# A change to a kernel

A Trainium2 kernel in Tile for eight cores. Each change is traced through the code before it is run; then its result is given, and at the end why.

## The inputs

From the reference program:

~~~python
kernel_name = 'mk_xattn_ffn_d1_seqx_r4_3c2c3c'
~~~

The reference program's inputs, by name, type and shape, before any split over the cores:

~~~text
x: bfloat16 [16, 256, 256]
ctx_1024: bfloat16 [16, 256, 256]
L0_xattn_ifgate_w: bfloat16 [16, 768]
L0_xattn_ifgate_b: bfloat16 [16]
L0_xattn_outnorm_w: bfloat16 [256]
L0_ffn_w1_w: bfloat16 [1024, 256]
L0_ffn_w1_s: bfloat16 [1024]
L0_ffn_w2_w: bfloat16 [1024, 256]
L0_ffn_w2_s: bfloat16 [1024]
L0_ffn_h1_w: bfloat16 [1024, 1024]
L0_ffn_h1_s: bfloat16 [1024]
L0_ffn_h2_w: bfloat16 [1024, 1024]
L0_ffn_h2_s: bfloat16 [1024]
L0_ffn_w3_w: bfloat16 [256, 1024]
L0_ffn_w3_s: bfloat16 [256]
~~~

## The kernel

This version passes the check below. Parts that the changes do not touch are left out, as marked.

~~~python
import ml_dtypes
import numpy as np
import concourse.bass as bass
import concourse.tile as tile
from concourse import mybir
from concourse.replica_groups import get_cc_xor_peer_info
BF = mybir.dt.bfloat16
F32 = mybir.dt.float32
I32 = mybir.dt.int32
AF = mybir.ActivationFunctionType
ALU = mybir.AluOpType
AX = mybir.AxisListType
CORES = ("core_a", "core_b", "hbm")
GROUPS = [list(range(8))]
def input_shard_spec():
    return {
        "x": (CORES, None, None),
        "ctx_1024": (CORES, None, None),
        "L0_ffn_w1_w": (CORES, None),
        "L0_ffn_w2_w": (CORES, None),
        "L0_ffn_h1_w": (CORES, None),
        "L0_ffn_h2_w": (CORES, None),
# ... lines 23 to 30 stand in the diff
    diag = (k[:, None] // 32 == (np.arange(132) // 33)[None, :]).astype(np.float32)
    sel = -((k[:, None] % 32 == np.arange(16)[None, :]) & (k[:, None] < 80)).astype(np.float32)
    return np.concatenate([sel, diag], axis=1).astype(ml_dtypes.bfloat16)
def kernel(tc, ins, outs):
    nc = tc.nc
    out = outs[0]
    x, ctx = ins["x"], ins["ctx_1024"]
    V, S, G, T = nc.vector, nc.scalar, nc.gpsimd, nc.tensor
    LN_SC = float(-0.5 * np.log(32.0))
    with (
        tc.tile_pool(name="sb", bufs=1) as sb,
        tc.tile_pool(name="wk", bufs=2) as wk,
        tc.tile_pool(name="psd", bufs=4, space=bass.MemoryType.PSUM) as psd,
        tc.tile_pool(name="psg", bufs=1, space=bass.MemoryType.PSUM) as psg,
        tc.tile_pool(name="psm", bufs=3, space=bass.MemoryType.PSUM) as psm,
    ):
        def mbank(shape, dt=F32):
            return psm.tile(shape, dt, name="mb", tag="mb")
        def dbank(shape, dt=F32):
            return psd.tile(shape, dt, name="db", tag="db")
        ctl = nc.inline_tensor(_consts(), name="ctl")
        x_sb = sb.tile([128, 4, 256], BF, name="x_sb")
        ctx_sb = sb.tile([128, 4, 256], BF, name="ctx_sb")
        cl = sb.tile([128, 148], BF, name="cl")
        gw = sb.tile([16, 768], BF, name="gw")
        gbias = sb.tile([128, 16], BF, name="gbias")
        w12n = sb.tile([128, 2, 256], BF, name="w12n")
# ... lines 58 to 84 stand in the diff
            G.affine_select(out=t[:], in_=t[:], pattern=[[step, 128]], compare_op=cmp, fill=off, base=base, channel_multiplier=mult)
            return t[:]
        ident = affine("ident", BF, 1.0, 0.0, -1, 1, 0, ALU.is_equal)
        maskn = affine("maskn", BF, 0.0, -30000.0, 1, -1, 0, ALU.is_ge)
        upper = affine("upper", F32, 1.0, 0.0, 1, -1, 0, ALU.is_ge)
        identf = affine("identf", F32, 1.0, 0.0, -1, 1, 0, ALU.is_equal)
        last = affine("last", F32, 1.0, 0.0, 0, 1, -127, ALU.is_equal)
        def const(name, shape, dt, value):
            t = sb.tile(shape, dt, name=name)
            V.memset(t[:], value)
            return t
        onesb = const("onesb", [128, 128], BF, 1.0)
        eps5 = const("eps5", [128, 1], F32, 1e-5)
        zero1 = const("zero1", [128, 1], F32, 0.0)
        mhalf = const("mhalf", [128, 8], F32, -0.5)
        neg15 = const("neg15", [128, 1], F32, -15.0)
        lnsc = const("lnsc", [128, 1], F32, LN_SC)
        onesf = const("onesf", [128, 128], F32, 1.0)
        ninf = const("ninf", [16, 256], F32, -3.0e38)
        a3 = const("a3", [128, 2, 80], BF, 0.0)
        mS = const("mS", [128, 256], BF, 0.0)
        aS = const("aS", [128, 256], BF, 0.0)
        nident = sb.tile([128, 128], BF, name="nident")
        V.tensor_scalar(out=nident[:], in0=ident, scalar1=-1.0, scalar2=None, op0=ALU.mult)
        vaug = sb.tile([128, 4, 8, 33], BF, name="vaug")
        V.memset(vaug[:, :, :, 32:33], 1.0)
        w12mine = sb.tile([128, 4, 128], BF, name="w12mine")
        h1mine = sb.tile([128, 8, 128], BF, name="h1mine")
        h2mine = sb.tile([128, 8 * 128 + 256], BF, name="h2mine")
        w12all = sb.tile([128, 8, 4, 128], BF, name="w12all")
        h1all = sb.tile([128, 8, 8, 128], BF, name="h1all")
        h2all = sb.tile([128, 8, 8 * 128 + 256], BF, name="h2all")
# ... lines 117 to 119 left out
        with (
            tc.collective(
                replica_groups=GROUPS, shared_outs=[w12all[:], h1all[:], h2all[:], stage[:]], sems=7
            ) as cc,
        ):
            sems = cc.sems
            ms = tc.manual_schedule(engines={E.PE, E.Activation, E.DVE, E.Pool})
            ms.__enter__()
            def exchange(k, dst, src, pattern):
                inc = cc.remote_dma_broadcast_einops(dst, src, remote_sem=sems[k], repeat=pattern)
                cc.wait_inc(sems[k], inc, acquire=[dst])
            order = [(0, 0), (0, 1), (1, 0), (1, 1)]
            xT = sb.tile([128, 2, 512], BF, name="xT")
            kT = sb.tile([128, 2, 512], BF, name="kT")
            gwT = sb.tile([128, 6, 16], BF, name="gwT")
            st = sb.tile([128, 4, 6], F32, name="st")
            mv = sb.tile([128, 4, 2], F32, name="mv")
# ... lines 137 to 146 stand in the diff
                remask(dps[b, i], warm)
            def remask(dp, warm=True):
                T.matmul(out=dp, lhsT=ident, rhs=maskn.unsqueeze(1).unsqueeze(1).to_broadcast([128, 2, 2, 128]), start=True, stop=warm)
            wbs = [mbank([128, 512])]
            def warm(n):
# ... lines 152 to 170 stand in the diff
            for g in range(2):
                pk = mbank([128, 512], BF) if g == 0 else dbank([128, 512], BF)
                for t in range(4):
                    T.transpose(out=pk[:, t * 128 : t * 128 + 128], in_=ctx_sb[:, t, g * 128 : g * 128 + 128], identity=ident)
                if g:
                    V.tensor_copy(out=kT[:, g, :], in_=pk[:])
                else:
                    S.copy(out=kT[:, g, :], in_=pk[:])
            S.activation(out=rs[:], in_=mv[:, :, 1], func=AF.Ln, bias=eps5[:])
            S.activation(out=rs[:], in_=rs[:], func=AF.Exp, scale=-0.5)
            gx = mbank([128, 5, 16])
            for c in range(2):
                T.matmul(out=gx[:, 4, :], lhsT=onesb[:], rhs=gwT[:, c, :], start=c == 0, stop=c == 1)
            for jb, (j, b) in enumerate(order):
                tok = (b * 2 + j) * 128
                for c in range(2):
                    T.matmul(out=gx[:, jb, :], lhsT=xT[:, c, tok : tok + 128], rhs=gwT[:, c, :], start=c == 0, stop=c == 1)
            gk = mbank([128, 4, 16])
            for jb, (j, b) in enumerate(order):
                tok = (b * 2 + j) * 128
                for n, c in enumerate((2, 4, 3, 5)):
                    T.matmul(out=gk[:, jb, :], lhsT=kT[:, c % 2, tok : tok + 128], rhs=gwT[:, c, :], start=n == 0, stop=n == 3)
            gs = sb.tile([128, 4, 16], F32, name="gs")
            pkb = sb.tile([128, 4, 16], F32, name="pkb")
            q_sb = sb.tile([128, 4, 256], BF, name="q_sb")
            def qnorm(t):
                jb = 2 * (t % 2) + t // 2
                V.tensor_scalar(out=q_sb[:, t, :], in0=x_sb[:, t, :], scalar1=mv[:, jb, 0:1], scalar2=rs[:, jb : jb + 1],
# ... lines 199 to 208 stand in the diff
            fu = sb.tile([128, 4, 8], F32, name="fu")
            S.activation(out=gs[:], in_=gs[:], func=AF.Exp, scale=2.0 / 15.0)
            S.activation(out=gs[:], in_=gs[:], func=AF.Ln, bias=1.0)
            S.activation(out=gr[:], in_=gs[:], func=AF.Exp, scale=-1.0)
            S.activation(out=fu[:], in_=gr[:, :, 8:16], func=AF.Exp, scale=30.0, bias=neg15[:])
            S.activation(out=fu[:], in_=fu[:], func=AF.Ln, bias=1.0)
            def apart(b, i, stop=False):
                for j in range(2):
                    T.matmul(out=dps[b, i][:, :, j, :], lhsT=aS[:, j * 128 : j * 128 + 128],
                             rhs=sel[:, 8 * b + i : 8 * b + i + 5 : 4, :], start=False, stop=stop and j == 1)
            def mpart(b, i, stop=False):
# ... lines 220 to 226 stand in the diff
                sl = slice(32 * i, 32 * i + 32)
                for g in range(2):
                    for j in range(2):
# ... lines 230 to 344 stand in the diff
            vws = []
            def stateweights(b):
                vw = wk.tile([128, 8, 33], BF, name="vw", tag="vw")
                G.tensor_tensor(out=vw[:], in0=vaug[:, 2 * b, :, :],
                                in1=ee[:, 8 * b : 8 * b + 8].unsqueeze(2).to_broadcast([128, 8, 33]), op=ALU.mult)
                vws.append(vw)
                G.tensor_tensor(out=qs[:, b, :].rearrange("p (h e) -> p h e", h=8), in0=q_sb[:, 2 * b + 1, :].rearrange("p (h e) -> p h e", h=8),
                                in1=ee[:, 16 + 8 * b : 24 + 8 * b].unsqueeze(2).to_broadcast([128, 8, 32]), op=ALU.mult)
            def qstrans(b):
# ... lines 354 to 376 stand in the diff
            xnT = sb.tile([128, 2, 512], BF, name="xnT")
# ... lines 378 to 396 stand in the diff
                for h in range(8):
# ... lines 398 to 413 stand in the diff
            def denom(t):
                b, j = divmod(t, 2)
                em = ee[:, 32 + 16 * j + 8 * b : 40 + 16 * j + 8 * b]
                dn = wk.tile([128, 8], F32, name="dn", tag="dn")
                V.scalar_tensor_tensor(out=dn[:], in0=num[:, t, :, 32], scalar=-1.0, in1=em, op0=ALU.mult, op1=ALU.max)
                dns[t] = dn
# ... lines 420 to 427 stand in the diff
                mss[t] = ms
            def fsum(t):
                ms = mss[t]
                f = wk.tile([128, 8], F32, name="f", tag="f")
                V.tensor_tensor(out=f[:], in0=ms[:], in1=dns[t][:], op=ALU.add)
                fs[t] = f
            def headnorm(t):
                f = fs[t]
                if t < 2:
                    S.activation(out=f[:], in_=f[:], func=AF.Ln, bias=zero1[:])
                    S.activation(out=f[:], in_=f[:], func=AF.Exp, scale=-0.5)
                else:
                    G.tensor_tensor(out=f[:], in0=f[:], in1=mhalf[:], op=ALU.pow)
            def heads(t):
                V.tensor_tensor(out=hh[:, t, :].rearrange("p (h e) -> p h e", h=8), in0=ng[:, t, :].rearrange("p (h e) -> p h e", h=8),
                                in1=fs[t][:].unsqueeze(2).to_broadcast([128, 8, 32]), op=ALU.mult)
            def addx(t):
                V.tensor_tensor(out=x1h[:, t, :], in0=hh[:, t, :], in1=x_sb[:, t, :], op=ALU.add)
            def stats(t):
                s2 = wk.tile([128, 6], F32, name="s2", tag="s2")
                V.bn_stats(out=s2[:], in_=x1h[:, t, :])
                s2s[t] = s2
            def aggr(t):
                m2 = wk.tile([128, 2], F32, name="m2", tag="m2")
                V.bn_aggr(out=m2[:], in_=s2s[t][:])
                r = wk.tile([128, 1], F32, name="r", tag="r")
                if t < 2:
                    S.activation(out=r[:], in_=m2[:, 1:2], func=AF.Ln, bias=eps5[:])
                    S.activation(out=r[:], in_=r[:], func=AF.Exp, scale=-0.5)
                else:
                    G.tensor_scalar(out=r[:], in0=m2[:, 1:2], scalar1=1e-5, scalar2=None, op0=ALU.add)
                    G.tensor_tensor(out=r[:], in0=r[:], in1=mhalf[:, 0:1], op=ALU.pow)
                m2s[t] = m2[:, 0:1]
                rss[t] = r[:]
            def residual(t0):
                heads(t0)
                addx(t0)
                heads(t0 + 1)
                stats(t0)
                addx(t0 + 1)
                aggr(t0)
                stats(t0 + 1)
                aggr(t0 + 1)
            def x1full(t):
                G.tensor_tensor(out=x1[:, t, :], in0=hh[:, t, :], in1=x_sb[:, t, :], op=ALU.add)
            pts = {}
            def xnorm(t):
                b, j = divmod(t, 2)
                V.tensor_scalar(out=xn[:, t, :], in0=x1h[:, t, :], scalar1=m2s[t],
                                scalar2=rss[t], op0=ALU.subtract, op1=ALU.mult)
                pt = mbank([128, 2, 128], BF) if t < 2 else dbank([128, 2, 128], BF)
                for g in range(2):
                    T.transpose(out=pt[:, g, :], in_=xn[:, t, g * 128 : g * 128 + 128], identity=ident)
                pts[t] = pt
            def xcopy(t):
                V.tensor_copy(out=xnT[:, :, t * 128 : t * 128 + 128], in_=pts[t][:])
            hA = sb.tile([128, 2, 8, 256], BF, name="hA")
            hB = sb.tile([128, 2, 8, 256], BF, name="hB")
            hC = sb.tile([128, 2, 8, 256], BF, name="hC")
# ... lines 487 to 525 stand in the diff
                return h2all[:, o, k * 128 : k * 128 + 128]
            def final_mm(t, z, ks):
                b, j = divmod(t, 2)
                for k in ks:
                    T.matmul(out=z[:], lhsT=hC[:, b, k, j * 128 : j * 128 + 128], rhs=h2all[:, k, 1024:1280], start=k == 0, stop=k == 7)
            def final(t, z):
                V.tensor_tensor(out=omine[:, t, :], in0=z[:], in1=x1[:, t, :], op=ALU.add)
            def hidden2_tile(j, p, split=False):
                z = dbank([128, 2, 128])
                for oi in range(2):
# ... lines 536 to 650 stand in the diff
            final_mm(2, zs[0], range(8))
            final(2, zs[0])
            hidden2_tile(1, 1)
            hidden2_tile(1, 2)
            hidden2_tile(1, 3, True)
            final_mm(3, zs[1], range(8))
            final(3, zs[1])
            ms.__exit__(None, None, None)
            for arm in tc.SwitchCoreId([E.Pool, E.SP]):
                rank = arm.logical % 8
                root = arm.logical - rank
                for t in range(4):
                    if rank:
                        peer = get_cc_xor_peer_info(arm.logical, rank, node_id_4=arm.node_id_4)
                        cc.remote_dma(stage[:, t, rank, :], omine[:, t, :], remote_sem=sems[3 + t], pid=peer.peer_pid,
                                      routing_id=peer.peer_routing_id, dma_engine_mask=peer.peer_dma_mask)
                    else:
# ... lines 668 to 674 left out
~~~

## The check

Each version is built for the chip and then run in the instruction-level simulator with its race detector on. The run must end, and the outputs must be finite and agree with the reference within bounds. A version can fail by a data race, a semaphore race, a deadlock, NaN or inf, wrong values, a read of memory that it has not written, or a refusal by the build. The simulator fills memory that was never written with NaN and refuses most reads of bytes that still belong to an earlier tile. Tile gives a tile its slot at its first write; tiles of one tag take their slots in the order in which the code first writes them, while other ready work may be reordered; a deadlock over slots is found when the kernel is built. The race detector takes semaphore waits and drains, with what follows from them, as order. Queue order serves between TensorE's matmuls and transposes, except in the row-tile case below; on another engine it does not order a compute instruction's write after an earlier compute instruction's read, whatever the distance. It also counts as data races, when nothing orders them, two engines on one PSUM bank and 32-partition quadrant, reads included; two matmuls from different row tiles of one tiling mode into one bank and quadrant; and two Pool instructions in which different Q7 cores both read or both write the same 16 partitions, the cores being counted from each operand's start partition. A wait on an engine's compute instruction covers its earlier compute instructions. Most reads of SBUF or PSUM bytes last written under another tensor's name are refused, padding included.

## Change 1, to the kernel above

~~~diff
--- before.py
+++ after.py
@@ -23,8 +23,6 @@
         "L0_ffn_w3_w": (None, CORES),
         "L0_ffn_w1_s": (CORES,),
         "L0_ffn_w2_s": (CORES,),
-        "L0_ffn_h1_s": (CORES,),
-        "L0_ffn_h2_s": (CORES,),
     }
 def _consts():
     k = np.arange(128)
@@ -58,27 +56,29 @@
         h1n = sb.tile([128, 1024], BF, name="h1n")
         h2n = sb.tile([128, 1024], BF, name="h2n")
         w3n = sb.tile([128, 2, 128], BF, name="w3n")
-        scb = sb.tile([128, 6], BF, name="scb")
+        scb = sb.tile([128, 4], BF, name="scb")
+        hs = sb.tile([16, 128], BF, name="hs")
         onw = sb.tile([128, 256], BF, name="onw")
         S.preload_act_table_set("natural_log_exp_and_others")
-        for b in range(2):
-            nc.sync.dma_start(out=x_sb[:, 2 * b : 2 * b + 2, :], in_=x[b].rearrange("(j p) d -> p j d", p=128))
+        nc.sync.dma_start(out=x_sb[:], in_=x.rearrange("b (j p) d -> p (b j) d", p=128))
         nc.sync.dma_start(out=gw[:], in_=ins["L0_xattn_ifgate_w"][:, :])
         nc.sync.dma_start(out=ctx_sb[:], in_=ctx.rearrange("b (j p) d -> p (b j) d", p=128))
         nc.sync.dma_start(out=cl[:], in_=ctl[:])
         nc.sync.dma_start(out=gbias[:], in_=ins["L0_xattn_ifgate_b"][None, :].to_broadcast([128, 16]))
         nc.sync.dma_start(out=w12n[:, 0, :], in_=ins["L0_ffn_w1_w"][:, :])
         nc.sync.dma_start(out=w12n[:, 1, :], in_=ins["L0_ffn_w2_w"][:, :])
-        for i, n in enumerate(("h1", "w1", "w2", "h2")):
+        for i, n in enumerate(("w1", "w2")):
             nc.sync.dma_start(out=scb[:, i : i + 1], in_=ins[f"L0_ffn_{n}_s"].rearrange("(p a) -> p a", a=1))
-            if i == 0:
-                nc.sync.dma_start(out=h1n[:], in_=ins["L0_ffn_h1_w"][:, :])
-        nc.sync.dma_start(out=scb[:, 4:6], in_=ins["L0_ffn_w3_s"].rearrange("(a p) -> p a", p=128))
+        nc.sync.dma_start(out=h1n[:], in_=ins["L0_ffn_h1_w"][:, :])
+        for i, n in enumerate(("h1", "h2")):
+            nc.sync.dma_start(out=hs[8 * i : 8 * i + 8, :], in_=ins[f"L0_ffn_{n}_s"].rearrange("(o p) -> o p", p=128))
+        nc.sync.dma_start(out=scb[:, 2:4], in_=ins["L0_ffn_w3_s"].rearrange("(a p) -> p a", p=128))
         nc.sync.dma_start(out=h2n[:], in_=ins["L0_ffn_h2_w"][:, :])
         nc.sync.dma_start(out=w3n[:], in_=ins["L0_ffn_w3_w"].rearrange("(a p) k -> p a k", p=128))
         nc.sync.dma_start(out=onw[:], in_=ins["L0_xattn_outnorm_w"][None, :].to_broadcast([128, 256]))
         diag = cl[:, 16:148]
-        sc = sb.tile([128, 6], F32, name="sc")
+        sc = sb.tile([128, 4], F32, name="sc")
+        hsT = sb.tile([128, 16], F32, name="hsT")
         def affine(name, dt, on, off, step, mult, base, cmp):
             t = sb.tile([128, 128], dt, name=name)
             G.memset(t[:], on)
@@ -137,10 +137,8 @@
             rs = sb.tile([128, 4], F32, name="rs")
             sel = sb.tile([128, 16, 128], BF, name="sel")
             G.tensor_copy(out=sel[:], in_=cl[:, 0:16].unsqueeze(2).to_broadcast([128, 16, 128]))
-            G.tensor_copy(out=sc[:, 0:1], in_=scb[:, 0:1])
-            G.tensor_scalar(out=h1n[:], in0=h1n[:], scalar1=sc[:, 0:1], scalar2=None, op0=ALU.mult)
+            G.tensor_copy(out=sc[:, 0:2], in_=scb[:, 0:2])
             G.tensor_copy(out=vaug[:, :, :, 0:32], in_=ctx_sb[:].rearrange("p t (h e) -> p t h e", h=8))
-            G.tensor_copy(out=sc[:, 3:6], in_=scb[:, 3:6])
             dps = {}
             def mask(b, i, warm=False):
                 dps[b, i] = dbank([128, 2, 2, 128])[:]
@@ -152,19 +150,16 @@
                 for _ in range(n):
                     T.matmul(out=wbs[-1][:], lhsT=onesb[:], rhs=onesb[:].unsqueeze(1).to_broadcast([128, 4, 128]), start=True, stop=True)
             warm(5)
-            pxs = [mbank([128, 512], BF), mbank([128, 512], BF)]
-            for b in range(2):
-                for g in range(2):
-                    for t in (2 * b, 2 * b + 1):
-                        T.transpose(out=pxs[g][:, t * 128 : t * 128 + 128], in_=x_sb[:, t, g * 128 : g * 128 + 128], identity=ident)
             for g in range(2):
-                S.copy(out=xT[:, g, :], in_=pxs[g][:])
+                px = mbank([128, 512], BF)
+                for t in range(4):
+                    T.transpose(out=px[:, t * 128 : t * 128 + 128], in_=x_sb[:, t, g * 128 : g * 128 + 128], identity=ident)
+                S.copy(out=xT[:, g, :], in_=px[:])
             pg = psg.tile([128, 6, 16], BF, name="pg", tag="gb")
             for c in range(6):
                 T.transpose(out=pg[:, c, :], in_=gw[:, c * 128 : c * 128 + 128], identity=ident[0:16, 0:16])
-            for b in range(2):
-                for j in range(2):
-                    V.bn_stats(out=st[:, 2 * j + b, :], in_=x_sb[:, 2 * b + j, :])
+            for jb, (j, b) in enumerate(order):
+                V.bn_stats(out=st[:, jb, :], in_=x_sb[:, 2 * b + j, :])
             V.tensor_copy(out=gwT[:], in_=pg[:])
             for jb in range(4):
                 V.bn_aggr(out=mv[:, jb, :], in_=st[:, jb, :])
@@ -199,10 +194,10 @@
                                 op0=ALU.subtract, op1=ALU.mult)
             V.tensor_tensor(out=gs[:], in0=gx[:, 4:5, :].to_broadcast([128, 4, 16]),
                             in1=mv[:, :, 0:1].to_broadcast([128, 4, 16]), op=ALU.mult)
+            qnorm(0)
             V.tensor_tensor(out=gs[:], in0=gx[:, 0:4, :], in1=gs[:], op=ALU.subtract)
             V.tensor_tensor(out=pkb[:], in0=gk[:], in1=gbias[:].unsqueeze(1).to_broadcast([128, 4, 16]), op=ALU.add)
             V.tensor_tensor(out=gs[:], in0=gs[:], in1=rs[:].unsqueeze(2).to_broadcast([128, 4, 16]), op=ALU.mult)
-            qnorm(0)
             V.tensor_tensor(out=gs[:], in0=gs[:], in1=pkb[:], op=ALU.add)
             qnorm(1)
             gr = sb.tile([128, 4, 16], F32, name="gr")
@@ -220,7 +215,6 @@
                 for g in range(2):
                     T.matmul(out=dps[b, i][:, g, :, :], lhsT=sel[:, 8 * b + 4 * g + i, :], rhs=mS[:], start=False, stop=stop and g == 1)
             Ss = sb.tile([128, 4, 512], BF, name="Ss")
-            S1 = sb.tile([128, 512], BF, name="S1")
             s1 = {}
             def scores(b, i):
                 sp = dbank([128, 2, 2, 128]) if b else mbank([128, 2, 2, 128])
@@ -230,115 +224,109 @@
                         tok = (2 * b + j) * 128
                         T.matmul(out=sp[:, g, j, :], lhsT=kT[sl, g, tok : tok + 128], rhs=qT[sl, g, tok : tok + 128],
                                  start=True, stop=True)
-                if b:
-                    s1[i] = sp
-                return sp[:].rearrange("p g j t -> p (g j t)")
-            def qtrans(b, pq):
+                s1[b, i] = sp[:].rearrange("p g j t -> p (g j t)")
+            def qtrans(b):
+                pq = mbank([128, 2, 256], BF)
                 for j in range(2):
                     for g in range(2):
                         T.transpose(out=pq[:, g, j * 128 : j * 128 + 128], in_=q_sb[:, 2 * b + j, g * 128 : g * 128 + 128], identity=ident)
+                return pq
             qT = sb.tile([128, 2, 512], BF, name="qT")
             mask(0, 0)
             mask(0, 1)
             mask(0, 2, True)
-            pq = mbank([128, 2, 256], BF)
-            qtrans(0, pq)
+            pq = qtrans(0)
             remask(dps[0, 2])
             remask(dps[0, 2])
             V.tensor_copy(out=qT[:, :, 0:256], in_=pq[:])
-            for i in range(3):
-                S.copy(out=Ss[:, i, :], in_=scores(0, i))
+            scores(0, 0)
+            S.copy(out=Ss[:, 0, :], in_=s1[0, 0])
+            scores(0, 1)
+            S.copy(out=Ss[:, 1, :], in_=s1[0, 1])
+            scores(0, 2)
+            S.copy(out=Ss[:, 2, :], in_=s1[0, 2])
             qnorm(2)
             qnorm(3)
-            V.tensor_copy(out=sc[:, 1:3], in_=scb[:, 1:3])
             for m in range(2):
-                V.tensor_scalar(out=w12n[:, m, :], in0=w12n[:, m, :], scalar1=sc[:, 1 + m : 2 + m], scalar2=None, op0=ALU.mult)
+                V.tensor_scalar(out=w12n[:, m, :], in0=w12n[:, m, :], scalar1=sc[:, m : 1 + m], scalar2=None, op0=ALU.mult)
             gb = psg.tile([128, 512], F32, name="gb", tag="gb")
             lp, a0, aT = gb[:, 0:32], gb[:, 64:80], gb[0:16, 128:384]
             fuf = fu[:].rearrange("p a h -> p (a h)")
             T.matmul(out=lp, lhsT=upper, rhs=fuf, start=True, stop=False)
             T.matmul(out=lp[:, 16:32], lhsT=onesf[:], rhs=fuf[:, 0:16], start=False, stop=True)
             aa = sb.tile([128, 32], F32, name="aa")
+            aaj = aa[:].rearrange("p (j h) -> p j h", j=2)
+            ar = sb.tile([128, 2, 16], F32, name="ar")
+            V.scalar_tensor_tensor(out=a3[:, :, 0:16].rearrange("p j (b h) -> p j b h", b=2),
+                                   in0=gr[:, :, 0:8].rearrange("p (j b) h -> p j b h", b=2), scalar=-30.0,
+                                   in1=lp.rearrange("p (j b h) -> p j b h", j=2, b=2), op0=ALU.mult, op1=ALU.add)
             V.scalar_tensor_tensor(out=aa[:].rearrange("p (a h) -> p a h", h=8), in0=gr[:, :, 0:8], scalar=-30.0,
                                    in1=lp.rearrange("p (a h) -> p a h", h=8), op0=ALU.mult, op1=ALU.add)
-            aaj = aa[:].rearrange("p (j h) -> p j h", j=2)
-            ar = sb.tile([128, 2, 16], F32, name="ar")
-            for j in range(2):
-                V.scalar_tensor_tensor(out=a3[:, j, 0:16].rearrange("p (b h) -> p b h", b=2), in0=gr[:, 2 * j : 2 * j + 2, 0:8], scalar=-30.0,
-                                       in1=lp[:, 16 * j : 16 * j + 16].rearrange("p (b h) -> p b h", b=2), op0=ALU.mult, op1=ALU.add)
             V.tensor_tensor(out=ar[:], in0=aaj, in1=a3[:, :, 0:16], op=ALU.subtract)
             V.tensor_copy(out=a3[:, :, 32:48], in_=ar[:])
             V.tensor_tensor(out=a3[:, :, 64:80], in0=ar[:], in1=a3[:, :, 32:48], op=ALU.subtract)
-            pwh = dbank([128, 8, 128], BF)
-            for k in range(8):
-                T.transpose(out=pwh[:, k, :], in_=h1n[:, k * 128 : k * 128 + 128], identity=ident)
+            V.tensor_tensor_scan(out=mS[0:16, :], data0=aT, data1=ninf[:], initial=-3.0e38, op0=ALU.max, op1=ALU.max)
+            remask(dps[0, 2])
             for j in range(2):
                 T.transpose(out=aT[:, j * 128 : j * 128 + 128], in_=aa[:, 16 * j : 16 * j + 16], identity=identf)
-            pa = mbank([80, 2, 128])
-            pw = mbank([128, 8, 128], BF)
+            pw = mbank([128, 4, 128], BF)
             for m in range(2):
                 for k in range(2):
                     T.transpose(out=pw[:, 2 * m + k, :], in_=w12n[:, m, k * 128 : k * 128 + 128], identity=ident)
+            pa = mbank([80, 2, 128])
             for j in range(2):
                 T.matmul(out=pa[:, j, :], lhsT=a3[:, j, :], rhs=nident[:], start=True, stop=True)
+            scores(0, 3)
+            remask(dps[0, 2], False)
             S.copy(out=aS[0:80, :], in_=pa[:].rearrange("p j t -> p (j t)"))
-            V.tensor_tensor_scan(out=mS[0:16, :], data0=aT, data1=ninf[:], initial=-3.0e38, op0=ALU.max, op1=ALU.max)
-            pq = pw[:, 4:8, :].rearrange("p (g j) t -> p g (j t)", g=2)
-            qtrans(1, pq)
-            S.copy(out=w12mine[:], in_=pw[:, 0:4, :])
+            S.copy(out=w12mine[:], in_=pw[:])
             exchange(0, w12all[:], w12mine[:], "R p k f -> S p R k f")
-            V.tensor_copy(out=qT[:, :, 256:512], in_=pq)
-            remask(dps[0, 2], False)
+            V.tensor_copy(out=Ss[:, 3, :], in_=s1[0, 3])
+            G.tensor_copy(out=sc[:, 2:4], in_=scb[:, 2:4])
+            for a in range(2):
+                G.tensor_scalar(out=w3n[:, a, :], in0=w3n[:, a, :], scalar1=sc[:, 2 + a : 3 + a], scalar2=None, op0=ALU.mult)
             Ds, Ps = {}, {}
             def decay(b, i):
                 dd = wk.tile([128, 512], BF, name="dd", tag=f"dd{i}")
                 S.activation(out=dd[:], in_=dps[b, i].rearrange("p g j t -> p (g j t)"), func=AF.Exp, bias=lnsc[:])
                 Ds[b, i] = dd
             def weigh(b, i):
-                if b and not i:
-                    src = S1[:]
-                elif b:
-                    src = s1[i][:].rearrange("p g j t -> p (g j t)")
-                else:
-                    src = Ss[:, i, :]
+                src = s1[b, i] if b else Ss[:, i, :]
                 pp = wk.tile([128, 2, 2, 128], BF, name="pp", tag=f"pp{i}")
                 V.tensor_tensor(out=pp[:].rearrange("p g j t -> p (g j t)"), in0=src, in1=Ds[b, i][:], op=ALU.mult)
                 Ps[b, i] = pp
-            sp3 = scores(0, 3)
             mpart(0, 0)
-            pm = mbank([128, 2, 16], BF)
+            apart(0, 0, True)
+            decay(0, 0)
+            pm = mbank([128, 3, 16], BF)
             for j in range(2):
                 T.transpose(out=pm[:, j, :], in_=mS[0:16, j * 128 : j * 128 + 128], identity=ident[0:16, 0:16])
-            apart(0, 0, True)
-            decay(0, 0)
+            T.transpose(out=pm[:, 2, :], in_=hs[:], identity=ident[0:16, 0:16])
             mT = sb.tile([128, 32], F32, name="mT")
-            V.tensor_copy(out=mT[:].rearrange("p (j h) -> p j h", j=2), in_=pm[:])
-            V.tensor_copy(out=h1mine[:], in_=pwh[:])
-            exchange(1, h1all[:], h1mine[:], "R p k f -> S p R k f")
+            V.tensor_copy(out=mT[:].rearrange("p (j h) -> p j h", j=2), in_=pm[:, 0:2, :])
             mpart(0, 1)
             apart(0, 1, True)
             decay(0, 1)
             T.matmul(out=a0, lhsT=last, rhs=mT[:, 0:16], start=True, stop=True)
-            V.tensor_copy(out=Ss[:, 3, :], in_=sp3)
             ee = sb.tile([128, 64], F32, name="ee")
             V.tensor_tensor(out=ee[:, 0:16], in0=aa[:, 0:16], in1=a0, op=ALU.subtract)
             V.scalar_tensor_tensor(out=ee[:, 16:32], in0=a0, scalar=LN_SC, in1=mT[:, 16:32], op0=ALU.add, op1=ALU.subtract)
             V.scalar_tensor_tensor(out=ee[:, 32:64], in0=lp, scalar=-15.0, in1=mT[:], op0=ALU.add, op1=ALU.subtract)
             S.activation(out=ee[:], in_=ee[:], func=AF.Exp)
+            V.tensor_copy(out=hsT[:], in_=pm[:, 2, :])
             mpart(0, 2)
             apart(0, 2, True)
             decay(0, 2)
-            weigh(0, 0)
-            weigh(0, 1)
-            weigh(0, 2)
             mask(0, 3)
             mpart(0, 3)
             apart(0, 3, True)
             decay(0, 3)
-            mask(1, 0)
-            mpart(1, 0)
-            apart(1, 0, True)
-            decay(1, 0)
+            weigh(0, 0)
+            weigh(0, 1)
+            weigh(0, 2)
+            pwh = dbank([128, 8, 128], BF)
+            for k in range(8):
+                T.transpose(out=pwh[:, k, :], in_=h1n[:, k * 128 : k * 128 + 128], identity=ident)
             gain = sb.tile([128, 256], BF, name="gain")
             qs = sb.tile([128, 2, 256], BF, name="qs")
             qsT = sb.tile([128, 2, 2, 128], BF, name="qsT")
@@ -354,23 +342,13 @@
                 pq = mbank([128, 2, 128], BF)
                 for g in range(2):
                     T.transpose(out=pq[:, g, :], in_=qs[:, b, g * 128 : g * 128 + 128], identity=ident)
-                V.tensor_copy(out=qsT[:, b], in_=pq[:])
+                S.copy(out=qsT[:, b], in_=pq[:])
             stateweights(0)
-            G.tensor_scalar(out=gain[:], in0=onw[:], scalar1=1.0, scalar2=None, op0=ALU.add)
-            stateweights(1)
-            pws = {}
             def h2_transposes():
                 pw = psg.tile([128, 8, 128], BF, name="ph2", tag="gb")
                 for k in range(8):
                     T.transpose(out=pw[:, k, :], in_=h2n[:, k * 128 : k * 128 + 128], identity=ident)
-                pws[2] = pw
-            def h2_send():
-                S.copy(out=h2mine[:, 0:1024], in_=pws[2][:].rearrange("p k f -> p (k f)"))
-                pw = mbank([128, 256], BF)
-                for k in range(2):
-                    T.transpose(out=pw[:, k * 128 : k * 128 + 128], in_=w3n[:, k, :], identity=ident)
-                S.copy(out=h2mine[:, 1024:1280], in_=pw[:])
-                exchange(2, h2all[:], h2mine[:], "R p f -> S p R f")
+                return pw
             x1 = sb.tile([128, 4, 256], F32, name="x1")
             x1h = sb.tile([128, 4, 256], BF, name="x1h")
             xn = sb.tile([128, 4, 256], BF, name="xn")
@@ -378,19 +356,18 @@
             num = sb.tile([128, 4, 8, 33], BF, name="num")
             hh = sb.tile([128, 4, 256], BF, name="hh")
             ng = sb.tile([128, 4, 256], BF, name="ng")
-            mss = {}
-            cbds, opb, sqs, dns, fs, s2s, m2s, rss = {}, {}, {}, {}, {}, {}, {}, {}
-            def state(b):
-                cp = mbank([128, 2, 132])
+            mss, cbds, opb, sqs, dns, fs, s2s, m2s, rss = {}, {}, {}, {}, {}, {}, {}, {}, {}
+            def state(b, bank):
+                cp = bank([128, 2, 132])
                 for g in range(2):
                     T.matmul(out=cp[:, g, :], lhsT=ctx_sb[:, 2 * b, g * 128 : g * 128 + 128],
                              rhs=vws[b][:, 4 * g : 4 * g + 4, :].rearrange("p h e -> p (h e)"), start=True, stop=True)
                 cbd = wk.tile([128, 2, 132], BF, name="cbd", tag="cbd")
                 V.tensor_tensor(out=cbd[:], in0=cp[:], in1=diag.unsqueeze(1).to_broadcast([128, 2, 132]), op=ALU.mult)
                 cbds[b] = cbd
-            def pv(t):
+            def pv(t, bank):
                 b, j = divmod(t, 2)
-                op = mbank([128, 8, 33])
+                op = bank([128, 8, 33])
                 if j:
                     for g in range(2):
                         T.matmul(out=op[:, 4 * g : 4 * g + 4, :], lhsT=qsT[:, b, g, :], rhs=cbds[b][:, g, :], start=g == 0, stop=False)
@@ -398,16 +375,11 @@
                     g, i = h // 4, h % 4
                     T.matmul(out=op[:, h, :], lhsT=Ps[b, i][:, g, j, :], rhs=vaug[:, t, h, :], start=j == 0, stop=j == 0 or h == 7)
                 opb[t] = op
-            def square(t):
+            def numer(t):
                 sq = wk.tile([128, 8, 32], F32, name="sq", tag="sq")
-                S.activation(out=sq[:], in_=num[:, t, :, 0:32], func=AF.Square, scale=float(32.0**-0.5))
+                S.activation(out=sq[:], in_=opb[t][:, :, 0:32], func=AF.Square, scale=float(32.0**-0.5))
+                S.copy(out=num[:, t], in_=opb[t][:])
                 sqs[t] = sq
-            def numer(t):
-                if t % 2:
-                    V.tensor_copy(out=num[:, t], in_=opb[t][:])
-                else:
-                    S.copy(out=num[:, t], in_=opb[t][:])
-                square(t)
             def gained(t):
                 G.tensor_tensor(out=ng[:, t, :].rearrange("p (h e) -> p h e", h=8), in0=num[:, t, :, 0:32],
                                 in1=gain[:].rearrange("p (h e) -> p h e", h=8), op=ALU.mult)
@@ -420,8 +392,9 @@
             def denom2(t):
                 dn = dns[t]
                 V.tensor_tensor(out=dn[:], in0=dn[:], in1=num[:, t, :, 32], op=ALU.max)
-                G.tensor_scalar(out=dn[:], in0=dn[:], scalar1=5e-5, scalar2=1e-3, op0=ALU.add, op1=ALU.mult)
-                G.tensor_tensor(out=dn[:], in0=dn[:], in1=dn[:], op=ALU.mult)
+                eng = V if t < 1 else G
+                eng.tensor_scalar(out=dn[:], in0=dn[:], scalar1=5e-5, scalar2=1e-3, op0=ALU.add, op1=ALU.mult)
+                eng.tensor_tensor(out=dn[:], in0=dn[:], in1=dn[:], op=ALU.mult)
             def meansq(t):
                 ms = wk.tile([128, 8], F32, name="ms", tag="ms")
                 V.tensor_reduce(out=ms[:], in_=sqs[t][:], axis=AX.X, op=ALU.add)
@@ -487,39 +460,25 @@
             def gbank(shape, dt=F32):
                 return psg.tile(shape, dt, name="zg", tag="gb")
             zz, sgs = {}, {}
-            def layer1(b, p, b1, b2):
-                layer1_mm(b, p, b1, b2)
-                layer1_act(b, p)
-            def layer1_mm(b, p, b1, b2):
-                z1, z2 = b1([128, 2, 256]), b2([128, 2, 256])
+            def layer1(b, j, hf, b1, b2):
+                z1, z2 = b1([128, 4, 128]), b2([128, 4, 128])
+                tok = 256 * b + 128 * j
                 for m, z in ((0, z1), (1, z2)):
-                    for oi in range(2):
+                    for oi in range(4):
                         for k in range(2):
-                            T.matmul(out=z[:, oi, :], lhsT=w12all[:, 2 * p + oi, 2 * m + k, :],
-                                     rhs=xnT[:, k, 256 * b : 256 * b + 256], start=k == 0, stop=k == 1)
-                zz[b, p] = z1, z2
-            def layer1_act(b, p):
-                silu(b, p)
-                glu(b, p)
-            def silu(b, p):
-                z1, z2 = zz[b, p]
-                sg = wk.tile([128, 2, 256], BF, name="sg", tag=f"sg{p}")
+                            T.matmul(out=z[:, oi, :], lhsT=w12all[:, 4 * hf + oi, 2 * m + k, :],
+                                     rhs=xnT[:, k, tok : tok + 128], start=k == 0, stop=k == 1)
+                sg = wk.tile([128, 4, 128], BF, name="sg", tag=f"sg{hf}")
                 S.activation(out=sg[:], in_=z1[:], func=AF.Silu)
-                sgs[b, p] = sg
-            def glu(b, p):
-                z1, z2 = zz[b, p]
-                sg = sgs[b, p]
-                V.tensor_tensor(out=hA[:, b, 2 * p : 2 * p + 2, :], in0=z2[:], in1=sg[:], op=ALU.mult)
-            def hidden_mm(src, wt, b, p, bank, between=None):
-                z = bank([128, 2, 256])
+                V.tensor_tensor(out=hA[:, b, 4 * hf : 4 * hf + 4, j * 128 : j * 128 + 128], in0=z2[:], in1=sg[:], op=ALU.mult)
+            def hidden_mm(src, wt, b, p, z, ks=range(8), sl=slice(0, 256)):
                 for oi in range(2):
-                    for k in range(8):
-                        T.matmul(out=z[:, oi, :], lhsT=wt(2 * p + oi, k), rhs=src[:, b, k, :], start=k == 0, stop=k == 7)
-                    if between and oi == 0:
-                        between()
-                return z
-            def gelu(dst, z, b, p):
-                S.activation(out=dst[:, b, 2 * p : 2 * p + 2, :], in_=z[:], func=AF.Gelu)
+                    for k in ks:
+                        T.matmul(out=z[:, oi, sl], lhsT=wt(2 * p + oi, k), rhs=src[:, b, k, sl], start=k == 0, stop=k == 7)
+            def gelu(layer, dst, z, b, p, sl=slice(0, 256), ois=range(2), zsl=None):
+                for oi in ois:
+                    o = 2 * p + oi
+                    S.activation(out=dst[:, b, o, sl], in_=z[:, oi, zsl or sl], func=AF.Gelu, scale=hsT[:, 8 * layer + o : 8 * layer + o + 1])
             def wt1(o, k):
                 return h1all[:, o, k, :]
             def wt2(o, k):
@@ -536,115 +495,139 @@
                     for k in range(8):
                         T.matmul(out=z[:, oi, :], lhsT=wt2(2 * p + oi, k), rhs=hB[:, 1, k, j * 128 : j * 128 + 128], start=k == 0, stop=k == 7)
                     if split:
-                        S.activation(out=hC[:, 1, 2 * p + oi, j * 128 : j * 128 + 128], in_=z[:, oi, :], func=AF.Gelu)
+                        gelu(1, hC, z, 1, p, TS[j], (oi,), slice(0, 128))
                         if oi == 0:
                             z = dbank([128, 2, 128])
                 if not split:
-                    S.activation(out=hC[:, 1, 2 * p : 2 * p + 2, j * 128 : j * 128 + 128], in_=z[:], func=AF.Gelu)
-            state(0)
+                    gelu(1, hC, z, 1, p, TS[j], range(2), slice(0, 128))
+            TS = (slice(0, 128), slice(128, 256))
+            G.tensor_scalar(out=gain[:], in0=onw[:], scalar1=1.0, scalar2=None, op0=ALU.add)
+            state(0, mbank)
             weigh(0, 3)
-            mask(1, 1)
-            mpart(1, 1)
-            apart(1, 1, True)
-            decay(1, 1)
+            mask(1, 0)
             qstrans(0)
-            pv(0)
-            pv(1)
+            pv(0, mbank)
+            V.tensor_copy(out=h1mine[:], in_=pwh[:])
+            pv(1, mbank)
             numer(0)
             numer(1)
+            exchange(1, h1all[:], h1mine[:], "R p k f -> S p R k f")
+            meansq(0)
+            denom(0)
+            denom2(0)
             gained(0)
-            denom(0)
+            fsum(0)
+            headnorm(0)
             denom(1)
-            denom2(0)
             denom2(1)
             gained(1)
-            meansq(0)
-            fsum(0)
-            headnorm(0)
             meansq(1)
             fsum(1)
             headnorm(1)
-            S.copy(out=S1[:], in_=scores(1, 0))
-            scores(1, 1)
-            for i in (2, 3):
+            mpart(1, 0)
+            apart(1, 0, True)
+            ph2 = h2_transposes()
+            pq = qtrans(1)
+            pw3 = mbank([128, 256], BF)
+            for k in range(2):
+                T.transpose(out=pw3[:, k * 128 : k * 128 + 128], in_=w3n[:, k, :], identity=ident)
+            for i in range(1, 4):
                 mask(1, i)
                 mpart(1, i)
                 apart(1, i, True)
+            S.copy(out=h2mine[:, 1024:1280], in_=pw3[:])
+            wbs.append(mbank([128, 512]))
+            warm(4)
+            stateweights(1)
+            residual(0)
+            silu0 = wk.tile([128, 1], F32, name="tiny", tag="tiny")
+            S.activation(out=silu0[:], in_=zero1[:], func=AF.Silu)
+            xnorm(0)
+            xcopy(0)
+            xnorm(1)
+            xcopy(1)
+            V.tensor_copy(out=h2mine[:, 0:1024], in_=ph2[:].rearrange("p k f -> p (k f)"))
+            exchange(2, h2all[:], h2mine[:], "R p f -> S p R f")
+            V.tensor_copy(out=qT[:, :, 256:512], in_=pq[:])
+            layer1(0, 0, 0, mbank, mbank)
+            layer1(0, 0, 1, mbank, gbank)
+            layer1(0, 1, 0, mbank, mbank)
+            layer1(0, 1, 1, mbank, gbank)
+            x1full(0)
+            x1full(1)
+            S.preload_act_table_set("natural_log_exp_and_others")
+            za = [mbank([128, 2, 256]), mbank([128, 2, 256])]
+            for i in range(4):
                 decay(1, i)
-            wbs.append(mbank([128, 512]))
-            warm(8)
-            residual(0)
-            for a in range(4):
-                G.tensor_scalar(out=h2n[:, 256 * a : 256 * a + 256], in0=h2n[:, 256 * a : 256 * a + 256], scalar1=sc[:, 3:4], scalar2=None, op0=ALU.mult)
-            for a in range(2):
-                G.tensor_scalar(out=w3n[:, a, :], in0=w3n[:, a, :], scalar1=sc[:, 4 + a : 5 + a], scalar2=None, op0=ALU.mult)
-            tiny = wk.tile([128, 1], F32, name="tiny", tag="tiny")
-            S.activation(out=tiny[:], in_=zero1[:], func=AF.Silu)
+            gelu0 = wk.tile([128, 1], F32, name="tiny", tag="tiny")
+            S.activation(out=gelu0[:], in_=zero1[:], func=AF.Gelu)
+            hidden_mm(hA, wt1, 0, 0, za[0], sl=TS[0])
+            hidden_mm(hA, wt1, 0, 1, za[1], sl=TS[0])
+            scores(1, 0)
+            weigh(1, 0)
+            scores(1, 1)
+            weigh(1, 1)
+            hidden_mm(hA, wt1, 0, 0, za[0], sl=TS[1])
             scores(1, 2)
-            xnorm(0)
-            weigh(1, 0)
-            xnorm(1)
-            xcopy(0)
-            xcopy(1)
-            weigh(1, 1)
+            weigh(1, 2)
             scores(1, 3)
-            weigh(1, 2)
             weigh(1, 3)
-            state(1)
-            layer1(0, 0, dbank, dbank)
-            layer1(0, 1, mbank, mbank)
+            hidden_mm(hA, wt1, 0, 1, za[1], sl=TS[1])
+            state(1, dbank)
             qstrans(1)
-            pv(2)
+            za.append(mbank([128, 2, 256]))
+            hidden_mm(hA, wt1, 0, 2, za[2])
+            pv(2, dbank)
+            pv(3, dbank)
             numer(2)
-            denom(2)
-            layer1_mm(0, 2, dbank, dbank)
-            silu(0, 2)
-            pv(3)
-            denom2(2)
-            gained(2)
             numer(3)
-            meansq(2)
-            fsum(2)
-            layer1_mm(0, 3, dbank, dbank)
-            headnorm(2)
-            glu(0, 2)
-            denom(3)
-            meansq(3)
-            denom2(3)
-            layer1_act(0, 3)
-            fsum(3)
-            headnorm(3)
-            gained(3)
-            h2_transposes()
-            h2_send()
-            za = [mbank([128, 2, 256]), mbank([128, 2, 256])]
-            for oi in range(2):
-                for ks in (range(6), range(6, 8)):
-                    for p in range(2):
+            for p in range(2):
+                gelu(0, hB, za[p], 0, p)
+            za.append(gbank([128, 2, 256]))
+            hidden_mm(hA, wt1, 0, 3, za[3])
+            gelu(0, hB, za[2], 0, 2)
+            gelu(0, hB, za[3], 0, 3)
+            for t in (2, 3):
+                denom(t)
+                meansq(t)
+                denom2(t)
+                fsum(t)
+                headnorm(t)
+                gained(t)
+            residual(2)
+            x1full(2)
+            x1full(3)
+            zb = [mbank([128, 2, 256]), mbank([128, 2, 256])]
+            for ks in (range(6), range(6, 8)):
+                for p in range(2):
+                    for oi in range(2):
                         for k in ks:
-                            T.matmul(out=za[p][:, oi, :], lhsT=wt1(2 * p + oi, k), rhs=hA[:, 0, k, :], start=k == 0, stop=k == 7)
-            residual(2)
-            for t in range(4):
-                x1full(t)
-            za.append(hidden_mm(hA, wt1, 0, 2, gbank))
-            xnorm(2)
-            za.append(hidden_mm(hA, wt1, 0, 3, mbank, lambda: xnorm(3)))
-            xcopy(2)
-            xcopy(3)
-            for p in range(4):
-                layer1(1, p, dbank, dbank)
-            for p in range(4):
-                gelu(hB, za[p], 0, p)
-            for p in range(4):
-                gelu(hB, hidden_mm(hA, wt1, 1, p, dbank), 1, p)
-            for p in range(4):
-                gelu(hC, hidden_mm(hB, wt2, 0, p, dbank), 0, p)
-            hidden2_tile(0, 0)
+                            T.matmul(out=zb[p][:, oi, :], lhsT=wt2(2 * p + oi, k), rhs=hB[:, 0, k, :], start=k == 0, stop=k == 7)
+            gelu(1, hC, zb[0], 0, 0)
+            gelu(1, hC, zb[1], 0, 1)
+            for p in (2, 3):
+                z = mbank([128, 2, 256])
+                hidden_mm(hB, wt2, 0, p, z)
+                gelu(1, hC, z, 0, p)
+                xnorm(p)
+                xcopy(p)
+            for j in range(2):
+                for hf in range(2):
+                    layer1(1, j, hf, dbank, dbank)
             zs = [mbank([128, 256]), mbank([128, 256])]
             for t in range(2):
                 final_mm(t, zs[t], range(8))
                 final(t, zs[t])
-            for p in range(1, 4):
+            for p in range(4):
+                z = dbank([128, 2, 256])
+                if p < 3:
+                    hidden_mm(hA, wt1, 1, p, z)
+                    gelu(0, hB, z, 1, p)
+                else:
+                    for j in range(2):
+                        hidden_mm(hA, wt1, 1, p, z, sl=TS[j])
+                        gelu(0, hB, z, 1, p, TS[j])
+            for p in range(4):
                 hidden2_tile(0, p)
             hidden2_tile(1, 0)
             zs = [mbank([128, 256]), mbank([128, 256])]
~~~

### Trace

1. The hunks in order.
- Inputs: `L0_ffn_h1_s` and `L0_ffn_h2_s` leave the shard spec.
- Loads: `scb` shrinks to 4 columns; `hs [16, 128]` and `hsT [128, 16]` are new; `x` comes in one DMA.
- Setup: the Pool scaling of `h1n` goes; `sc` columns are renumbered; the `x` transposes use one `px` bank per g.
- `qnorm(0)` moves up; `S1` goes; `scores` stores into `s1[b, i]`; `qtrans` allocates its own mbank.
- Gate block: `a3` written by one instruction for both j; `tensor_tensor_scan` moved; `pwh` moved; `pm` gains a third slice for `hs`.
- `state`, `pv` take a bank function; `numer` reads PSUM; `denom2` picks an engine.
- Layer1 is tiled by token halves; `gelu` gains a per-partition `scale`.
- The tail schedule is reordered over tags `mb` (3 slots), `db` (4) and `gb` (1).

2. Scale vectors. `hs[8 * i : 8 * i + 8, :]` is loaded from `rearrange("(o p) -> o p", p=128)`. With the shard entries gone, the whole 1024-element vector is taken as the input, so i=0 fills rows 0-7 and i=1 rows 8-15: all 16 rows. `T.transpose(out=pm[:, 2, :], in_=hs[:], identity=ident[0:16, 0:16])` gives `[128, 16]`, and `V.tensor_copy(out=hsT[:], in_=pm[:, 2, :])` comes before any `gelu`. Column `8 * layer + o` holds the scale of feature 128·o + p, and partition p of `z[:, oi, :]` is that feature. Scaling the rows of a weight equals scaling its output, and ACTIVATE takes a `[128, 1]` scale pointer. This holds.

3. `sc`: `G.tensor_copy(out=sc[:, 0:2], ...)` precedes `V.tensor_scalar(... sc[:, m : 1 + m])`, m = 0, 1, and loads put w1 and w2 in columns 0 and 1. `sc[:, 2:4]` is written before the `w3n` loop reads columns 2 and 3. All columns are covered.

4. The `x` load. `"b (j p) d -> p (b j) d"` puts index 2b+j in dim 1, and `V.bn_stats(out=st[:, jb, :], in_=x_sb[:, 2 * b + j, :])` with `order` gives jb = 2j+b as before. The transposes for t = 0..3 fill 512 columns of each `px`. Agreement.

5. The gate block, in written order. First `T.matmul(out=lp, ...)` twice, where `lp = gb[:, 0:32]`. Next come the two `scalar_tensor_tensor` writes to `a3` and `aa`. The merged `a3` form takes `[128, 2, 2, 8]` views on all sides: j=0 reads `gr` rows 0, 1 and `lp` columns 0-15, j=1 rows 2, 3 and columns 16-31. One PSUM input only, so VectorE may run it.

6. Then:
`V.tensor_tensor_scan(out=mS[0:16, :], data0=aT, data1=ninf[:], ...)`
`remask(dps[0, 2])`
`T.transpose(out=aT[:, j * 128 : j * 128 + 128], in_=aa[:, 16 * j : 16 * j + 16], identity=identf)`.
Who writes `aT` before the scan? `aT` is `gb[0:16, 128:384]`, bytes 512 to 1535 of the bank on partitions 0-15. Before the scan, `gb` received only `lp`, bytes 0 to 127. The sole writers of `aT` are the two transposes, and the diff leaves them after the scan. In the old text the scan stood after them, following `S.copy(out=aS[0:80, :], ...)`; that line is deleted, and no second scan remains.

7. Could a scheduler put the transposes first? Dependencies follow the written order: a read before a write is a write-after-read edge, so the transposes wait for the scan. `tc.manual_schedule(engines={E.PE, E.Activation, E.DVE, E.Pool})` is also open here. The scan cannot slide behind its data on any schedule.

8. What lies in those bytes? The slot of tag `gb` was held earlier by `pg [128, 6, 16]` in bf16, 192 bytes, so bytes 0-191 only. In the printed code bytes 512-1535 of that bank are therefore unwritten by any tile, and certainly unwritten under `gb`. The scan reads 16 by 256 floats that this kernel never produced. The simulator fills such memory with NaN. If the read itself were let through, `mS` would feed `mpart`, `pm`, `mT` and `ee`, and NaN or a useless maximum would travel into the decay; the read is still the earlier event.

9. The remaining places. The db tag: `pk`, masks (0,0), (0,1), (0,2) fill four slots; mask (0,3) takes `pk`'s, `pwh` takes (0,0)'s after `decay(0, 0)`, and masks (1,0) to (1,3) follow `decay(0, 1)`, `decay(0, 2)`, `decay(0, 3)` and `V.tensor_copy(out=h1mine[:], in_=pwh[:])`. `scores(1, i)` come after the four `decay(1, i)`. No cycle there.

10. The mb tag: `pq = qtrans(1)`, `pw3` and the warm bank occupy three slots, while `pq` is read only by `V.tensor_copy(out=qT[:, :, 256:512], in_=pq[:])`, after `xcopy(1)` on VectorE. Do `xnorm(0)` and `xnorm(1)` need its slot? Slots come from a free pool: `pw3` is released by its `S.copy` to `h2mine`, and the warm bank after `warm(4)`, so the two `pt` tiles can take those. If allocation were strictly rotating this would be a cycle, but slots are not described that way.

11. `za` uses three mbanks and the `gb` slot; the gelus reading them are written before `zb` is allocated. `ph2` holds the `gb` slot until the copy into `h2mine`, written before `layer1(0, 0, 1, mbank, gbank)`. `x1full` and the `final` calls keep write before read.

12. Weighing. The certain fault is the scan reading `aT` ahead of the transposes; it is early in the program and does not depend on timing. The slot question in step 10 is only a possibility, and a remote one. The forecast is a read of never-written PSUM; NaN reported as the symptom is the closest alternative.

Verdict before the run: it reads memory that it has not written, or goes out of bounds (chance of passing: 3 in 100).

### Result

The version read memory that it had not written, or went out of bounds.

~~~text
concourse.bass_interp.WorkerFailure: Worker process crashed during simulation: 1 (exit code 1), 2 (exit code 1), 3 (exit code 1), 4 (exit code 1), 5 (exit code 1), 6 (exit code 1), 7 (exit code 1), 8 (exit code 1)
Worker 1 raised RuntimeError: Attempt to read data for psum tensor gb_337 (id: 16) accessed memory that's uninitialized
(The other workers' errors are in this exception's `raised`, and on stderr.)
~~~

## Trying a fix

Step 6 found it: tensor `gb_337` in the message is `gb`, and the scan reads its slice `aT` before either transpose writes it. The scan must follow both. Separately, in the `zb` loops, `oi=1` restarts a bank whose `oi=0` sum is open; each sum must finish first.

~~~diff
--- before.py
+++ after.py
@@ -266,8 +266,8 @@
             V.tensor_copy(out=a3[:, :, 32:48], in_=ar[:])
             V.tensor_tensor(out=a3[:, :, 64:80], in0=ar[:], in1=a3[:, :, 32:48], op=ALU.subtract)
-            V.tensor_tensor_scan(out=mS[0:16, :], data0=aT, data1=ninf[:], initial=-3.0e38, op0=ALU.max, op1=ALU.max)
             remask(dps[0, 2])
             for j in range(2):
                 T.transpose(out=aT[:, j * 128 : j * 128 + 128], in_=aa[:, 16 * j : 16 * j + 16], identity=identf)
+            V.tensor_tensor_scan(out=mS[0:16, :], data0=aT, data1=ninf[:], initial=-3.0e38, op0=ALU.max, op1=ALU.max)
             pw = mbank([128, 4, 128], BF)
             for m in range(2):
@@ -599,7 +599,7 @@
             x1full(3)
             zb = [mbank([128, 2, 256]), mbank([128, 2, 256])]
-            for ks in (range(6), range(6, 8)):
-                for p in range(2):
-                    for oi in range(2):
+            for oi in range(2):
+                for ks in (range(6), range(6, 8)):
+                    for p in range(2):
                         for k in ks:
                             T.matmul(out=zb[p][:, oi, :], lhsT=wt2(2 * p + oi, k), rhs=hB[:, 0, k, :], start=k == 0, stop=k == 7)
~~~

Both halves of `aT` are written when the scan reads them, and `mpart(0, 0)` still follows the scan. No tile or slot is added. With `oi` outermost, `start` for `oi=1` comes after k=7 of `oi=0`, so k=6 and k=7 add to the first six products instead of overwriting them. The `mb`, `db` and `gb` orders show no cycle; the remaining risk is a fault in the large reordered tail, or in left-out lines. Chance of passing: 80 in 100.

The patched version passed the check.

The run confirms the patched version as a whole in the simulator; it was not run on a chip. The scan move cures the reported read, and the scan waits only for what it consumes. The `zb` hunk, which no run tested alone, gives up part of the reordering: 12 matmuls, not 24, now precede the first that needs `hB` at k = 6. Another place to mend does not show in the printed code.

## Why change 1 failed

The deciding rule, that a version may not read memory it has not written, comes from the check's description. Here a write that stands later in the program cannot serve, because it waits for the earlier read. Before the change, the scan stood after both transposes, and that order protected it.

The `zb` loops break a second rule, which the failing run did not reach. Each `zb[p]` is one whole bank. By the Trainium skill's PSUM page, a first matmul of a group clears the written-bits of the whole bank on its quadrants, and a matmul that finds a clear bit overwrites. So `oi` = 1 cleared the bits while the sum of `oi` = 0 stood at k = 5, and k = 6 would have replaced that sum.

A chip would be harmed by the early scan too. The same page says that PSUM data persists from whatever kernel ran before on the core, so the running maximum would be taken over stale values (zeros in the first kernel of a fresh process) and reach `mpart`, `mT` and `ee`. No chip run shows it.

The trace in hindsight. The forecast before the first run was right. Steps 6 and 8 decided it, and they hold; their byte counts, recounted, stand.

The trace missed a fault: step 11 looks at the slots of `zb` and not at its loop order, which leaves two accumulation groups open in one bank. By the PSUM rule that gives wrong values, though no run showed it.

Step 2 rests on a guess that an input without a shard entry arrives whole; step 10 on one about how free slots are chosen. Neither decided the outcome. The failing run crashed in simulation, so it had got past the build, where a deadlock over slots is found; that already removes the deadlock doubt of step 10. The patched version keeps the lines of step 2, and its values agree with the reference.

To carry over. When a change moves a consumer of a PSUM sub-view such as `aT`, list the writers of those bytes and confirm that every write whose values it needs stands earlier in program order; a write to another part of the same bank, such as `lp`, does not serve. When it reorders matmul loops, confirm that each group in a bank and 32-partition quadrant has had its last matmul before the next `start` there.
